# A change to a kernel

A Trainium2 kernel in raw Bass. Each change is traced through the code before it is run; then its result is given, and at the end why.

## The inputs

From the reference program:

~~~python
kernel_name = 'mk_perceiver_d1_seqx_r4_1a2707'
~~~

The reference program's inputs, by name, type and shape:

~~~text
x: float32 [4, 256, 256]
ctx_768: float32 [4, 4096, 192]
L0_xattn_wq: float32 [256, 256]
L0_xattn_bq: float32 [256]
L0_xattn_wk: float32 [256, 192]
L0_xattn_bk: float32 [256]
L0_xattn_wv: float32 [256, 192]
L0_xattn_bv: float32 [256]
L0_xattn_wo: float32 [256, 256]
L0_xattn_bo: float32 [256]
L0_attn_w_qkv: float32 [256, 768]
L0_attn_b_qkv: float32 [768]
L0_attn_w_out: float32 [256, 256]
L0_attn_b_out: float32 [256]
L0_ffn_Wr: float32 [256, 16]
L0_ffn_br: float32 [16]
L0_ffn_W1: float32 [16, 256, 1024]
L0_ffn_b1: float32 [16, 1024]
L0_ffn_W2: float32 [16, 1024, 256]
L0_ffn_b2: float32 [16, 256]
~~~

## The kernel

This version passes the check below. Parts that the changes do not touch are left out, as marked.

~~~python
from contextlib import ExitStack
import numpy as np
import concourse.bass as bass
from concourse import mybir
F32 = mybir.dt.float32
BF16 = mybir.dt.bfloat16
F32R = mybir.dt.float32r
U32 = mybir.dt.uint32
I32 = mybir.dt.int32
ACT = mybir.ActivationFunctionType
ALU = mybir.AluOpType
AX_X = mybir.AxisListType.X
P = 128
BATCH, SEQ, EMB = 4, 256, 256
KV, CTX = 4096, 192
HEADS, HD = 16, 16
TOK = BATCH * SEQ
TT = TOK // P
BT = SEQ // P
KE = EMB // P
# ... lines 21 to 30 left out
K_AT, Q_AT = (0, HD, NEG + NP), (0, HD, NEG + NP)
# ... lines 32 to 34 left out
ROOT_BITS = float(0x5F3759DF)
INVERSE_BITS = float(0x7EF311C7)
# ... lines 37 to 40 left out
H = P // 2
FULL, SPLIT = 17, 7
TILES = FULL + SPLIT
LAST = GROUPS - 1
# ... lines 45 to 52 stand in the diff
def split(j):
    return ORDER[j] >= FULL
def split_no(j):
    return sum(split(i) for i in range(j))
# ... lines 57 to 84 left out
LEAD_PIECES, FIRST_AT = lead_pieces()
FIRST_AT.update((2 * j - 23, [("v", 0, j)]) for j in range(12, KT // 2))
ONES_AT = {-33: 0, -27: 2, -21: 4}
S_BANKS = (0, 2)
# ... lines 89 to 95 stand in the diff
X_BANK, O_BANK = 6, 7
TOK_BANKS = (X_BANK, 0)
class Tally:
    def __init__(self, sem):
        self.sem, self.n = sem, 0
    def up(self):
        self.n += 1
        return self.sem
# ... lines 104 to 122 left out
    b, at = divmod(n + KT, NG * KT)
# ... lines 124 to 126 left out
    g, at = divmod(n + KT, KT)
    if at == KT - 3 and 0 <= g < GROUPS:
        jobs.append(("neg", g))
    g, at = divmod(n - KT, KT)
# ... lines 131 to 147 left out
        after = {job[0] for job in side_jobs(n + 1)} if n + 1 < STEPS else set()
# ... lines 149 to 174 left out
        self.nc, self.at = nc, at
    def tile(self, name, shape, dt=F32):
        n = int(np.prod(shape))
        size = (n * (2 if dt == BF16 else 4) + 31) // 32 * 32
        v = self.nc.alloc_sbuf_tensor_at(name, [P, n], dt, offset=self.at)[:, :]
        self.at += size
        assert self.at <= self.nc.sbuf_usable_end, (name, self.at)
        if len(shape) == 2:
            v = v.rearrange("p (a b) -> p a b", a=shape[0])
        elif len(shape) == 3:
            v = v.rearrange("p (a b c) -> p a b c", a=shape[0], b=shape[1])
        return v
def build(nc, a, out, scratch):
    ctx = ExitStack()
    with ctx:
        def semaphore(name):
            return ctx.enter_context(nc.semaphore(name))
        def semaphores(*names):
            return [semaphore(n) for n in names]
        psum = ctx.enter_context(nc.psum_tensor("psum", [P, 8 * CH], F32))
        def bank(i, n=1):
            return psum[:, i * CH:(i + n) * CH]
        sp_all = Space(nc, (nc.sbuf_base + 31) // 32 * 32)
        x = sp_all.tile("x", (TT, EMB))
        identf = sp_all.tile("identf", (P,))
# ... lines 200 to 254 left out
        xn3 = s3.tile("xn3", (TT, EMB))
# ... lines 256 to 262 left out
        row_no = s3.tile("row_no", (P,))
# ... lines 264 to 268 left out
        before = s3.tile("before", (P,), BF16)
# ... lines 270 to 283 left out
        both = s3.tile("both", (TT, BANKS), BF16)
# ... lines 285 to 316 left out
        s4 = Space(nc, routed)
# ... lines 318 to 342 left out
        placesf = s4.tile("placesf", (2, 2 * TT))
        in_tile = s4.tile("in_tile", (2 * TT, TILES))
        at_tile = s4.tile("at_tile", (2 * TT, TILES + 2 * LATE), F32R)
        gate_hi = s4.tile("gate_hi", (TT, 2), F32R)
        gate_lo = s4.tile("gate_lo", (TT, 2), F32R)
        late_parts = s4.tile("late_parts", (2 * LATE,))
        late_gate = s4.tile("late_gate", (LATE,))
        late_at = s4.tile("late_at", (LATE, TT))
        at_row = s4.tile("at_row", (2 * TT, P), F32R)
        spare = s4.tile("spare", (TILES,))
        second = s4.tile("second", (TILES,))
        from_row = s4.tile("from_row", (TILES,), U32)
        to_row = s4.tile("to_row", (TILES,), U32)
        w1s = [s4.tile(f"w1s{i}", (KE, HID)) for i in range(RING)]
        w2s = [s4.tile(f"w2s{i}", (HC, EMB)) for i in range(RING)]
        b1s = [s4.tile(f"b1s{i}", (HC,)) for i in range(RING)]
        xin = [s4.tile(f"xin{i}", (EMB,)) for i in range(XRING)]
        xTt = [s4.tile(f"xTt{i}", (KE, P)) for i in range(2)]
        hid = [s4.tile(f"hid{i}", (HC, P)) for i in range(2)]
# ... lines 362 to 367 stand in the diff
        ld_ctx = [semaphore(f"ld_ctx{c}") for c in range(NCH // 2)]
        ld_k = [semaphore(f"ld_k{i}") for i in range(FIRST_QUADS - 1)]
        ld_duo = [semaphore(f"ld_duo{i}") for i in range(2)]
        st_qk, pool_lo = semaphores("st_qk", "pool_lo")
# ... lines 372 to 397 left out
        pe_count, pe_rank, dve_owns, pe_owner, dve_owner, dve_atrow, pe_pair, dve_from, dve_to, pool_gate = semaphores(
            "pe_count", "pe_rank", "dve_owns", "pe_owner", "dve_owner", "dve_atrow", "pe_pair", "dve_from", "dve_to", "pool_gate")
        ld_w12 = [semaphore(f"ld_w12{i}") for i in range(RING)]
        ld_x = [semaphore(f"ld_x{i}") for i in range(XRING)]
        pe_x, dve_xT, pe_up, act_h, dve_h, pe_y, dve_y = semaphores(
            "pe_x", "dve_xT", "pe_up", "act_h", "dve_h", "pe_y", "dve_y")
        pe_third, dve_third, dve_root3, pool_rows3 = semaphores(
            "pe_third", "dve_third", "dve_root3", "pool_rows3")
        dve_attile, pool_attile = semaphores("dve_attile", "pool_attile")
        act_raw, dve_raw, pe_hid, pool_ends0 = semaphores("act_raw", "dve_raw", "pe_hid", "pool_ends0")
        st_y = [semaphore(f"st_y{i}") for i in range(YRING)]
        pe_gT, act_gT, pe_b2, dve_b2, dve_out, st_o = semaphores(
            "pe_gT", "act_gT", "pe_b2", "dve_b2", "dve_out", "st_o")
        ld_y = [semaphore(f"ld_y{b}") for b in range(BATCH)]
        st_zero, dve_late, dve_chosen, pe_late = semaphores("st_zero", "dve_late", "dve_chosen", "pe_late")
        pe_lategate = semaphore("pe_lategate")
# ... lines 414 to 429 left out
        def load_q(e, g):
# ... lines 431 to 436 left out
            for s in range(3):
                for i in range(2):
                    at = hg % 2 * 64 + i * 32
                    dst = queries[g % 3][64 * i + Q_AT[s]:64 * i + Q_AT[s] + HD].bitcast(F32)
# ... lines 441 to 444 left out
                    e.dma_start(dst, src).then_inc(ld_q[g % 3], 16)
        block = ctx.enter_context(nc.Block())
        @block.tensor
        def _(e):
# ... lines 449 to 775 left out
            def early(j):
                dst = bank(M_BANKS[j % 2])
# ... lines 778 to 841 left out
            def keep_busy(n, to):
                for _ in range(n):
                    e.matmul(bank(to)[:, 0:P], identb, identb, start=True, stop=True)
# ... lines 845 to 857 left out
            for i in range(1, PAIRS):
# ... lines 859 to 868 left out
                elif i == QK_AT:
                    for m in range(2 * KE):
                        qk_half(1, m, bank(m)).then_inc(pe_half, 1)
                elif i == V_AT:
# ... lines 873 to 889 left out
            keep_busy(6, L3_BANKS[1])
# ... lines 891 to 897 left out
            keep_busy(26, T3_BANKS[1])
            turn3(3)
            turn3(2)
            keep_busy(6, T3_BANKS[0])
# ... lines 902 to 911 left out
            keep_busy(28, 5)
# ... lines 913 to 918 left out
            keep_busy(40, 5)
            e.wait_ge(pool_gate, 1)
            e.matmul(bank(6)[:, 0:P], gate.rearrange("p t e -> p (t e)"), identf, start=True, stop=True).then_inc(pe_gT, 1)
            e.wait_ge(dve_owns, 1)
# ... lines 923 to 950 stand in the diff
                for n in loads:
                    e.wait_ge(ld_w12[n % RING], 48 * (n // RING + 1))
# ... lines 953 to 960 stand in the diff
                        e.wait_ge((act_h, dve_h)[hb], j - 1)
                    dst = bank(2 * (j % 2) + hb)
                    if split(j):
                        for k in range(KE):
                            for half in range(2):
                                rows = slice(half * H, half * H + H)
                                i = e.matmul(dst[rows], xTt[j % 2][:, k, rows], w1s[w[half]][:, k, hb * CH:(hb + 1) * CH],
                                             start=(k == 0), stop=(k == KE - 1))
                    else:
                        for q in range(HC // 2):
                            hc = hb * (HC // 2) + q
                            for k in range(KE):
                                i = e.matmul(dst[:, q * P:(q + 1) * P], w1s[w[0]][:, k, hc * P:(hc + 1) * P], xTt[j % 2][:, k],
                                             start=(k == 0), stop=(k == KE - 1))
                    i.then_inc(pe_up, 1)
            def turn_hidden(j):
                for hb in range(2):
                    e.wait_ge((act_raw, dve_raw)[hb], split_no(j) + 1)
                    for q in range(HC // 2):
                        at = (hb * (HC // 2) + q) * P
                        i = e.transpose(bank(2 * (j % 2) + hb)[:, q * P:(q + 1) * P], hid_raw[:, at:at + P], identf)
                    i.then_inc(pe_hid, 1)
            def down(j):
# ... lines 984 to 987 left out
                dst = bank(4 + j % 2)[:, 0:EMB]
                for hc in range(HC):
                    if hc == HC // 2:
                        e.wait_ge(dve_h, j + 1)
                    if split(j):
                        for half in range(2):
                            rows = slice(half * H, half * H + H)
                            i = e.matmul(dst[rows], hid[j % 2][:, hc, rows], w2s[w[half]][:, hc],
                                         start=(hc == 0), stop=(hc == HC - 1))
                    else:
                        i = e.matmul(dst, hid[j % 2][:, hc], w2s[w[0]][:, hc], start=(hc == 0), stop=(hc == HC - 1))
# ... lines 999 to 1008 stand in the diff
                    turn_hidden(s - 1)
            def to_tokens(i, late):
                t = e.matmul(bank(i // 2)[:, i % 2 * EMB:(i % 2 + 1) * EMB], at_row[:, late * TT + i].bitcast(F32),
                             yout[(TILES - LATE + late) % YRING], start=(late == 0), stop=(late == LATE - 1))
                if i % 2 and late == LATE - 1:
                    t.then_inc(pe_late, 1)
            e.wait_ge(dve_chosen, 4 * LATE)
            e.wait_ge(dve_y, TILES - 1)
            to_tokens(0, 0)
            to_tokens(2, 0)
            e.wait_ge(dve_y, TILES)
            for i in range(TT):
                for late in range(LATE):
# ... lines 1022 to 1024 left out
        def _(e):
# ... lines 1026 to 1029 left out
            def key_ones(place):
                for hh in range(2):
                    e.activation(keys[:, hh, place:place + 2],
                                 identf[:, 0:1].rearrange("p (a b) -> p a b", a=1).broadcast_to([P, 2, CH]),
# ... lines 1034 to 1039 left out
            def empty(job):
# ... lines 1041 to 1049 left out
                elif kind == "k":
# ... lines 1051 to 1056 left out
                elif kind == "kk":
# ... lines 1058 to 1062 left out
                elif kind == "v":
# ... lines 1064 to 1086 left out
            def ocopy(g):
# ... lines 1088 to 1090 left out
                e.activation(o_raw, bank(O_BANK)[:, 0:SEQ], ACT.Copy).then_inc(act_ocopy, 1)
            def ocopy2(p):
# ... lines 1093 to 1095 left out
                e.activation(o_raw2[2 if p == PAIRS - 1 else p % 2], bank(O_BANK)[:, 0:SEQ], ACT.Copy).then_inc(act_ocopy2, 1)
# ... lines 1097 to 1134 left out
            def neg_rows(p):
# ... lines 1136 to 1138 left out
                e.activation(neg_rows2[p % 2], bank(X_BANK)[:, 0:SEQ], ACT.Copy).then_inc(x_free, 1)
            def half(n):
# ... lines 1141 to 1148 left out
                else:
                    t = n - 3 * KE
                    i = e.activation(vals2_of[:, TT // 2 + t, :, 0:HD],
                                     bank(t)[:, 0:EMB].rearrange("p (h w) -> p h w", w=HD), ACT.Copy)
# ... lines 1153 to 1162 left out
            def row3():
                i = upper[0]
                e.wait_ge(dve_root3, 2)
                e.activation(xn3[:, i], x[:, i], ACT.Identity, scale=rstd[:, i:i + 1], bias=sq[:, i:i + 1]).then_inc(act_rows, 1)
            upper = range(TT // 2, TT)
            def turned3(b, n):
                e.wait_ge(pe_t3, n)
                e.activation(xT3[b].rearrange("p k t -> p (k t)"), bank(T3_BANKS[b]), ACT.Copy).then_inc(act_t3, 1)
# ... lines 1171 to 1174 left out
            def close_rest():
# ... lines 1176 to 1180 left out
                e.dma_start(total2[p // 2 % 2][rows],
                            raw[HD::32].rearrange("p (o t) -> p o t", o=1).broadcast_to([GH, HD, SEQ])).then_inc(land, 16)
# ... lines 1183 to 1201 left out
            turned3(1, 2)
            row3()
            turned3(3, 3)
            turned3(2, 4)
# ... lines 1206 to 1211 stand in the diff
                if split(j):
                    n = split_no(j)
                    if n:
                        e.wait_ge(pe_hid, 2 * n)
                    e.activation(hid_raw[:, 0:CH], src, ACT.Copy).then_inc(act_raw, 1)
# ... lines 1217 to 1225 left out
            by_pair = scratch["rows_y"][0:2 * TOK].rearrange("(c p i) e -> p c i e", c=2, i=TT)
            for i in range(YRING):
                e.wait_ge(st_y[i], y_stored(i, TILES - LATE))
            for b in range(BATCH):
                e.dma_start(picked[:, TT + b * BT:TT + (b + 1) * BT], by_pair[:, 1, b * BT:(b + 1) * BT]).then_inc(
                    ld_y[b], 16)
        @block.vector
        def _(e):
            own = Tally(dve_seq)
            def statistics(tiles):
# ... lines 1236 to 1243 left out
                e.tensor_scalar(half_var[:, sl], mv[:, sl, 1], EPS, -0.5, ALU.add, ALU.mult).then_inc(own.up(), 1)
            def root_first(tiles):
# ... lines 1246 to 1248 left out
                e.tensor_scalar(r.bitcast(I32), v.bitcast(I32), -0.5, ROOT_BITS, ALU.mult, ALU.add).then_inc(own.up(), 1)
                e.wait_ge(dve_seq, own.n)
                e.tensor_tensor(c, r, r, ALU.mult).then_inc(own.up(), 1)
                e.wait_ge(dve_seq, own.n)
                e.scalar_tensor_tensor(c, c, 2.0 * CUBE, h, ALU.mult, ALU.mult).then_inc(own.up(), 1)
                e.wait_ge(dve_seq, own.n)
                e.scalar_tensor_tensor(c, c, 1.25 / CUBE, c, ALU.add, ALU.mult).then_inc(own.up(), 1)
            def root_rest(tiles, last=None):
# ... lines 1257 to 1259 left out
                e.scalar_tensor_tensor(r, c, 1.875, r, ALU.add, ALU.mult).then_inc(own.up(), 1)
                e.wait_ge(dve_seq, own.n)
                e.tensor_tensor(c, r, r, ALU.mult).then_inc(own.up(), 1)
                e.wait_ge(dve_seq, own.n)
                e.tensor_tensor(c, c, h, ALU.mult).then_inc(own.up(), 1)
                e.wait_ge(dve_seq, own.n)
                e.scalar_tensor_tensor(r, c, 1.5, r, ALU.add, ALU.mult).then_inc(last if last else own.up(), 1)
# ... lines 1267 to 1269 left out
            def apply(xn, tiles, done):
                e.wait_ge(dve_seq, own.n)
                for i in tiles:
                    e.tensor_scalar(xn[:, i], x[:, i], mv[:, i, 0:1], rstd[:, i:i + 1],
                                    ALU.subtract, ALU.mult).then_inc(done, 1)
# ... lines 1275 to 1315 left out
            def guess(u):
# ... lines 1317 to 1320 left out
                e.tensor_scalar(inverse.bitcast(I32), total.bitcast(I32), -1.0, INVERSE_BITS, ALU.mult, ALU.add).then_inc(dve_guess, 1)
# ... lines 1322 to 1357 left out
            def add_third(qt):
# ... lines 1359 to 1361 left out
                e.tensor_tensor(x[:, i], bank(W_BANKS[qt])[:, 0:EMB], x[:, i], ALU.add).then_inc(dve_third, 1)
            def add_out2(b):
# ... lines 1364 to 1366 left out
                e.tensor_tensor(rows, bank(X_BANK).rearrange("p (t c) -> p t c", t=BT), rows, ALU.add).then_inc(x_free, 1)
            def add_last():
# ... lines 1369 to 1371 left out
                e.tensor_tensor(rows, bank(X_BANK).rearrange("p (t c) -> p t c", t=BT), rows, ALU.add).then_inc(x_free, 1)
                e.wait_ge(x_free, X_NO["out"] + 1)
            def add_last2():
                for qt in range(BT):
# ... lines 1376 to 1378 left out
                    e.tensor_tensor(x[:, i], bank(L3_BANKS[qt])[:, 0:EMB], x[:, i], ALU.add).then_inc(dve_lastx, 1)
# ... lines 1380 to 1415 left out
            e.scalar_tensor_tensor(sq[:, BT:], mv[:, BT:, 0], -1.0, rstd[:, BT:], ALU.mult, ALU.mult).then_inc(dve_root1, 1)
# ... lines 1417 to 1451 left out
            def logits(part):
# ... lines 1453 to 1455 left out
                e.tensor_tensor(logit[:, part * TT // 2:(part + 1) * TT // 2],
                                bank((X_BANK, O_BANK)[part])[:, 0:TT // 2 * BANKS].rearrange("p (t e) -> p t e", t=TT // 2),
                                over_tiles(br, TT // 2), ALU.add).then_inc(own.up(), 1)
            def choose(part):
# ... lines 1460 to 1470 left out
                for c in range(2):
                    e.tensor_tensor(hot[c][:, sl], over_tiles(bank_no, nt), over_banks(idxf[:, sl, c], nt),
                                    ALU.is_equal).then_inc(own.up(), 1)
                e.wait_ge(dve_seq, own.n)
                e.tensor_tensor(both[:, sl], hot[0][:, sl], hot[1][:, sl], ALU.add).then_inc(dve_both, 1)
# ... lines 1476 to 1519 left out
            e.scalar_tensor_tensor(sq[:, shifted], mv[:, shifted, 0], -1.0, rstd[:, shifted], ALU.mult, ALU.mult).then_inc(dve_root3, 1)
# ... lines 1521 to 1525 left out
            e.tensor_tensor(less, logit, top8[:, :, 0:1].broadcast_to([P, TT, BANKS]), ALU.subtract).then_inc(dve_sub, 1)
            e.tensor_tensor(less2, top8[:, :, 0:2], top8[:, :, 0:1].broadcast_to([P, TT, 2]), ALU.subtract).then_inc(dve_sub, 1)
            e.wait_ge(pe_count, 1)
            counts = bank(4)[:, 0:BANKS]
            e.tensor_tensor(filled, counts.rearrange("p (k e) -> p k e", k=1).broadcast_to([P, 2, BANKS]),
                            round_up.rearrange("p (k e) -> p k e", e=1).broadcast_to([P, 2, BANKS]),
                            ALU.add).then_inc(own.up(), 1)
# ... lines 1533 to 1539 left out
            for n, d in enumerate((1, 2, 4, 8)):
                dst = ends[n % 2]
                e.wait_ge(dve_seq, own.n)
                e.tensor_tensor(dst[:, :, BANKS:], src[:, :, BANKS:], src[:, :, BANKS - d:2 * BANKS - d],
                                ALU.add).then_inc(own.up(), 1)
                src = dst
# ... lines 1546 to 1548 left out
                elif n == 2:
                    e.reciprocal(prec, psumr).then_inc(own.up(), 1)
                elif n == 3:
                    e.tensor_tensor(gates, prob2, prec.rearrange("p (t o) -> p t o", o=1).broadcast_to([P, TT, 2]),
                                    ALU.mult).then_inc(dve_gates, 1)
            last_tile = src[:, :, BANKS:]
            e.tensor_tensor(halves, own_tiles[:, 1], own_tiles[:, 0], ALU.subtract).then_inc(own.up(), 1)
            e.tensor_scalar_mul(own_rows, own_tiles[:, 0], float(P)).then_inc(own.up(), 1)
            e.wait_ge(dve_seq, own.n - 2)
            e.tensor_tensor(start, last_tile, own_tiles, ALU.subtract).then_inc(own.up(), 1)
            e.tensor_scalar(ends_row, last_tile[:, 0], float(P), None, ALU.mult).then_inc(own.up(), 1)
            e.wait_ge(dve_seq, own.n - 1)
            e.tensor_tensor(back, start[:, 1], start[:, 0], ALU.subtract).then_inc(own.up(), 1)
            e.tensor_scalar_mul(start_row, start[:, 0], float(P)).then_inc(own.up(), 1)
            e.wait_ge(dve_seq, own.n - 1)
            e.tensor_scalar(twice, back, 2.0, -float(2 * SPLIT - 1), ALU.mult, ALU.add).then_inc(own.up(), 1)
            e.tensor_tensor(half_of, halves, bank_no, ALU.mult).then_inc(own.up(), 1)
            e.wait_ge(dve_seq, own.n - 1)
            e.tensor_tensor(back, back, twice, ALU.max).then_inc(own.up(), 1)
            e.scalar_tensor_tensor(owns[0], start_row, place_row[:, 0:1], bank_no, ALU.is_le, ALU.mult).then_inc(own.up(), 1)
            e.wait_ge(dve_seq, own.n - 1)
            e.tensor_scalar(leap, back, -float(H), float(H * (PLACES - 1)), ALU.mult, ALU.add).then_inc(own.up(), 1)
            e.scalar_tensor_tensor(owns[1], ends_row, place_row[:, 0:1], bank_no, ALU.is_le, ALU.mult).then_inc(own.up(), 1)
            e.scalar_tensor_tensor(owns[2], back, place_back[:, 0:1], half_of, ALU.is_equal, ALU.mult).then_inc(own.up(), 1)
# ... lines 1573 to 1576 left out
            e.tensor_tensor(owns[0], owns[0], owns[2], ALU.add).then_inc(own.up(), 1)
# ... lines 1578 to 1582 left out
            e.tensor_tensor(slot_of, rank, over_tiles(start_row), ALU.add).then_inc(own.up(), 1)
            e.wait_ge(dve_seq, own.n - 1)
            e.scalar_tensor_tensor(past, past, 0.0, over_tiles(leap), ALU.is_ge, ALU.mult).then_inc(own.up(), 1)
            e.wait_ge(pe_owner, 1)
            e.tensor_copy(owner[0:1], bank(2)[0:1, 0:len(LOADS)]).then_inc(dve_owner, 1)
            e.wait_ge(dve_seq, own.n)
            e.tensor_tensor(slot_of, slot_of, past, ALU.add).then_inc(own.up(), 1)
            e.wait_ge(dve_seq, own.n)
            e.tensor_tensor(selected, slot_of.rearrange("p t e -> p (t e)").rearrange("p (c n) -> p c n", c=1).broadcast_to(
                [P, 2, TT * BANKS]), hots.rearrange("p c t e -> p c (t e)"), ALU.mult).then_inc(own.up(), 1)
            e.wait_ge(dve_seq, own.n)
            e.tensor_reduce(slotf, selected.rearrange("p c (t e) -> p (c t) e", e=BANKS), AX_X, ALU.add).then_inc(own.up(), 1)
            e.wait_ge(dve_seq, own.n)
            e.tensor_copy(slot_i, slotf).then_inc(own.up(), 1)
            e.wait_ge(dve_seq, own.n)
            e.tensor_scalar(places[:, 0], slot_i, 7, None, ALU.logical_shift_right).then_inc(own.up(), 1)
            e.tensor_scalar(places[:, 1], slot_i, P - 1, None, ALU.bitwise_and).then_inc(own.up(), 1)
# ... lines 1600 to 1613 stand in the diff
            e.wait_ge(dve_seq, own.n)
            e.scalar_tensor_tensor(second, pair, -1.0, second, ALU.add, ALU.subtract).then_inc(own.up(), 1)
            e.wait_ge(dve_seq, own.n)
            e.tensor_scalar_max(from_row, second, 0.0).then_inc(dve_from, 1)
            e.scalar_tensor_tensor(spare, pair, 0.0, spare_no, ALU.is_equal, ALU.mult).then_inc(own.up(), 1)
            e.wait_ge(dve_seq, own.n)
            e.scalar_tensor_tensor(to_row, pair, -1.0, spare, ALU.add, ALU.add).then_inc(dve_to, 1)
            for i in range(TT // 2):
                e.wait_ge(pe_b2, i + 1)
                rows = x[:, 2 * i:2 * i + 2]
                e.tensor_tensor(rows, bank(B2_BANKS[i]).rearrange("p (t c) -> p t c", t=2), rows, ALU.add).then_inc(dve_b2, 1)
            at = [P, LATE, TT]
# ... lines 1626 to 1639 stand in the diff
                if split_no(j):
                    e.wait_ge(pe_hid, 2 * split_no(j))
                e.tensor_copy(hid_raw[:, CH:], bank(2 * (j % 2) + 1)).then_inc(dve_raw, 1)
            def hidden(j):
                if split(j):
                    e.wait_ge(pe_hid, 2 * split_no(j) + 2)
                else:
                    e.wait_ge(pe_up, 2 * j + 2)
                if j > 1:
                    e.wait_ge(pe_y, j - 1)
                for q in range(HC // 2):
                    hc = HC // 2 + q
                    for half in range(2 if split(j) else 1):
                        cols = slice(half * H, half * H + H) if split(j) else slice(0, P)
                        i = e.tensor_scalar(hid[j % 2][:, hc, cols], bank(2 * (j % 2) + 1)[:, q * P:(q + 1) * P][:, cols],
                                            b1s[load_of(j, half) % RING][:, hc:hc + 1], 0.0, ALU.add, ALU.max)
                i.then_inc(dve_h, 1)
            def result(j):
# ... lines 1658 to 1660 left out
                if j < TILES - LATE:
                    e.tensor_copy(yout[j % YRING], bank(4 + j % 2)[:, 0:EMB]).then_inc(dve_y, 1)
                else:
                    late = j - (TILES - LATE)
                    e.wait_ge(dve_late, 2)
                    e.tensor_scalar(yout[j % YRING], bank(4 + j % 2)[:, 0:EMB], late_gate[:, late:late + 1], None,
                                    ALU.mult).then_inc(dve_y, 1)
            def choose(late, part):
                e.wait_ge(dve_late, 1)
                at = [P, BT, P]
                some = slice(part * BT, part * BT + BT)
                e.tensor_tensor(at_row[:, late * TT:(late + 1) * TT][:, some],
                                late_at[:, late, some].rearrange("p (n o) -> p n o", o=1).broadcast_to(at),
                                row_no.rearrange("p (o r) -> p o r", o=1).broadcast_to(at), ALU.is_equal).then_inc(dve_chosen, 1)
            def weigh(b):
                e.wait_ge(ld_y[b], 32)
                for c in range(2):
                    for i in range(b * BT, (b + 1) * BT):
                        if c:
                            e.wait_ge(dve_seq, own.n - BT + 1)
                        e.scalar_tensor_tensor(x[:, i], picked[:, c * TT + i], gates[:, i, c:c + 1], x[:, i],
                                               ALU.mult, ALU.add).then_inc(own.up(), 1)
            def late_rows(b):
                e.wait_ge(pe_late, b + 1)
                e.wait_ge(dve_seq, own.n)
                rows = x[:, b * BT:(b + 1) * BT]
# ... lines 1687 to 1693 stand in the diff
                if s == TILES + 1:
                    weigh(0)
                    weigh(1)
                if s >= 2:
                    result(s - 2)
                if 1 <= s < TILES + 1 and split(s - 1):
                    hidden(s - 1)
                if 8 <= s < 8 + 4 * LATE:
# ... lines 1702 to 1708 left out
        def _(e):
# ... lines 1710 to 1770 left out
            def norm(u):
                o = o_close[:, u % KE]
                e.wait_ge(dve_guess, u + 1)
                for _ in range(3):
                    e.tensor_tensor(error, total, inverse, ALU.mult).then_inc(own.up(), 1)
                    e.wait_ge(pool_seq, own.n)
                    e.tensor_scalar(error, error, -1.0, 2.0, ALU.mult, ALU.add).then_inc(own.up(), 1)
                    e.wait_ge(pool_seq, own.n)
                    e.tensor_tensor(inverse, inverse, error, ALU.mult).then_inc(own.up(), 1)
                    e.wait_ge(pool_seq, own.n)
                e.tensor_tensor(o, o, inverse, ALU.mult).then_inc(pool_omul, 1)
                e.wait_ge(pool_omul, u + 1)
                e.tensor_scalar_add(o, o, bv[:, u % KE:u % KE + 1]).then_inc(pool_norm, 1)
            def add_out(b):
                e.wait_ge(act_s, done(("out", b)))
                rows = x[:, b * BT:(b + 1) * BT]
                e.tensor_tensor(rows, rows, otmp, ALU.add).then_inc(pool_xadd, 1)
            def add_bias(tiles, bias):
                for i in tiles:
                    e.tensor_tensor(x[:, i], x[:, i], bias, ALU.add).then_inc(pool_bias, 1)
# ... lines 1791 to 1796 left out
            e.tensor_copy(identb, identf).then_inc(pool_identb, 1)
# ... lines 1798 to 1849 left out
            def norm_two(u):
                o = o_close2[u // KE % 2][:, u % KE]
                e.wait_ge(dve_rec2, u + 1)
                e.tensor_tensor(o, o, inverse2, ALU.mult).then_inc(pool_omul2, 1)
# ... lines 1854 to 1857 left out
            for u in range(WIDE // 2):
# ... lines 1859 to 1862 left out
                if u in (KE * (BATCH - 1) - 2, KE * (BATCH - 1) - 1):
                    e.wait_ge(dve_root3, 1)
                    half = (u - KE * (BATCH - 1) + 2) * BT
                    for i in range(half, half + BT):
                        e.tensor_scalar(xn3[:, i], x[:, i], mv[:, i, 0:1], rstd[:, i:i + 1],
                                        ALU.subtract, ALU.mult).then_inc(pool_rows3, 1)
# ... lines 1869 to 1871 left out
            e.tensor_tensor(gate, hot[0], gates[:, :, 0:1].broadcast_to([P, TT, BANKS]), ALU.mult).then_inc(own.up(), 1)
            e.tensor_tensor(gtmp, hot[1], gates[:, :, 1:2].broadcast_to([P, TT, BANKS]), ALU.mult).then_inc(own.up(), 1)
            e.wait_ge(pool_seq, own.n)
            e.tensor_tensor(gate, gate, gtmp, ALU.add).then_inc(pool_gate, 1)
# ... lines 1876 to 1879 left out
            e.wait_ge(dve_attile, 1)
            for half in range(2):
                some = slice(half * TT, half * TT + TT)
                e.tensor_tensor(at_tile[:, some, 0:TILES], in_tile[:, some],
                                pair_no[:, some].rearrange("p (n o) -> p n o", o=1).broadcast_to([P, TT, TILES]),
                                ALU.mult).then_inc(pool_attile, 1)
            at = [P, 2, TT, LATE]
            for part, values in enumerate((gate_hi, gate_lo)):
                columns = slice(TILES + part * LATE, TILES + (part + 1) * LATE)
                e.tensor_tensor(at_tile[:, :, columns].rearrange("p (c t) n -> p c t n", c=2),
                                in_tile[:, :, FULL - LATE:FULL].rearrange("p (c t) n -> p c t n", c=2),
# ... lines 1891 to 1914 stand in the diff
        def _(e):
            def scatter_pair(f, c, part, landed):
                to = slot(4 * f + 2 * c)
                for i in range(2):
# ... lines 1919 to 1929 left out
            def store_quad(f):
                g, c = f // 2, f % 2 * 4
                for part in range(2):
                    e.wait_ge((split_high, split_low)[part], f + 1)
                    for i in range(2):
                        src = (key_high, key_low)[part][64 * i:64 * i + 64]
                        e.dma_start(scratch[("k_high", "k_low")[part]][g * 64:g * 64 + 64, (c + 2 * i) * CH:(c + 2 * i + 2) * CH],
                                    src.rearrange("p c k -> p (c k)").bitcast(F32)).then_inc(st_qk, 16)
            def store_two(q, part):
# ... lines 1939 to 1941 left out
                e.dma_start(scratch[("k_high", "k_low")[part]][at:at + P, 2 * p * CH:(2 * p + 2) * CH],
                            (key_high, key_low)[part].rearrange("p c k -> p (c k)").bitcast(F32)).then_inc(st_qk, 16)
            def load_duo(d):
# ... lines 1945 to 1952 left out
                for s in range(3):
                    for i in range(2):
                        at = 64 * i + K_AT[s]
                        row = g * 64 + 32 * i
                        e.dma_start(keys[at:at + HD, :, to:to + 2].bitcast(F32),
                                    scratch[("k_high", "k_low")[K_PART[s]]][row:row + 32, 2 * p * CH:(2 * p + 2) * CH]).then_inc(ld_duo[d % 2], 16)
# ... lines 1959 to 1961 left out
            def close_up(g, raw, dst, beside):
# ... lines 1963 to 1966 left out
                for j in range(GH):
                    if g == GROUPS + WIDE - 1 and j == GH - 1:
                        return
                    e.dma_start(dst[rows.start + HD * j:rows.start + HD * (j + 1), hg // 2],
                                raw[32 * j:32 * j + HD]).then_inc(ld_o[g % 2], 16)
                e.dma_start(beside[rows], raw[HD::32].rearrange("p (o t) -> p o t", o=1).broadcast_to([GH, HD, SEQ])).then_inc(ld_o[g % 2], 16)
            e.dma_start(x[:, 0:BT], a["x"][:, 0:BT]).then_inc(ld_tok0, 16)
            e.dma_start(identf, a["identf"]).then_inc(ld_const, 16)
# ... lines 1975 to 1985 left out
            for n in range(-LEAD, STEPS):
                if n == 4 - LEAD:
                    load_q(e, 1)
                    for dst, src in ((wo, "woT"), (bv, "bv"), (bo_bc, "bo"), (bk_two, "bk_two")):
                        e.dma_start(dst, a[src]).then_inc(ld_w, 16)
                for job in side_jobs(n - 2):
# ... lines 1992 to 1996 left out
                    elif job == ("q", KE - 1):
                        load_q(e, 2)
                        e.wait_ge(pool_q, KE + 1)
                        for name, src in (("q_high", query_high), ("q_low", query_low)):
                            e.dma_start(scratch[name].rearrange("(k p) t -> p k t", p=P), src.bitcast(F32)).then_inc(st_qk, 16)
# ... lines 2002 to 2021 left out
            for dst, src in ((wqkv, "w_qkv"), (bqkv, "b_qk"), (bo2, "b_out"), (hmask, "hmask"), (wmask, "wmask"),
                             (bv2, "b_v"), (wo2, "w_out")):
                e.dma_start(dst, a[src]).then_inc(ld_b, 16)
            e.wait_ge(act_ocopy, GROUPS)
            close_up(LAST, o_raw, o_close, total)
            for dst, src in ((wr, "Wr"), (br, "br"), (b2, "b2"), (bank_no, "bank_no"),
                             (round_up, "round_up"), (place_row, "place_row"), (place_back, "place_back"), (tile_no, "tile_no"),
                             (row_no, "row_no"), (pair_no, "pair_no"), (spare_no, "spare_no"), (before_f, "before"),
                             (eighths, "eighths")):
                e.dma_start(dst, a[src]).then_inc(ld_c, 16)
            e.dma_start(scratch["rows_y"][0:2 * TOK].rearrange("(c p) e -> p c e", p=P),
                        a["zeros"].rearrange("p (o e) -> p o e", o=1).broadcast_to([P, 2 * TT, EMB])).then_inc(st_zero, 16)
# ... lines 2034 to 2040 left out
            for part in range(2):
# ... lines 2042 to 2047 left out
                e.dma_start(scratch["rows_x"].rearrange("(p i) e -> p i e", i=TT)[:, sl], xn3[:, sl]).then_inc(st_rows, 16)
            def load_weights(n):
                i, j = n % RING, LOADS[n][1]
                if n >= RING:
                    e.wait_ge(pe_y, LOADS[n - RING][1] + 1)
# ... lines 2053 to 2059 stand in the diff
                e.dma_start(b1s[i], a["b1"][bass.ds(owns, 1)].rearrange("o p k -> p (o k)")).then_inc(ld_w12[i], 16)
            e.wait_ge(dve_owner, 1)
            for n in range(len(LOADS)):
                load_weights(n)
            by_pair = scratch["rows_y"][0:2 * TOK].rearrange("(c p i) e -> p c i e", c=2, i=TT)
            for i in range(YRING):
                e.wait_ge(st_y[i], y_stored(i, TILES - LATE))
            for b in range(BATCH):
                e.dma_start(picked[:, b * BT:(b + 1) * BT], by_pair[:, 0, b * BT:(b + 1) * BT]).then_inc(ld_y[b], 16)
# ... lines 2069 to 2072 left out
def layouts(i):
# ... lines 2074 to 2087 left out
    def spread(v):
        return np.ascontiguousarray(np.broadcast_to(v, (P,) + v.shape))
# ... lines 2090 to 2141 left out
def kernel(**inputs):
# ... lines 2143 to 2150 left out
    scratch = {}
    for name, n in (("rows_x", TOK), ("rows_y", 2 * TOK + TILES * P)):
        scratch[name] = nc.dram_tensor(name, (n, EMB), F32, kind="Internal").ap()
    for name, n, width in (("k_high", GROUPS * 64, KV), ("k_low", GROUPS * 64, KV), ("q_high", KE * P, TOK), ("q_low", KE * P, TOK)):
        scratch[name] = nc.dram_tensor(name, (n, width), F32, kind="Internal").ap()
# ... lines 2156 to 2158 left out
~~~

## The check

Each version is built for the chip and then run in the instruction-level simulator with its race detector on. The run must end, and the outputs must be finite and agree with the reference within bounds. A version can fail by a data race, a semaphore race, a deadlock, NaN or inf, wrong values, a read of memory that it has not written, or a refusal by the build. The simulator fills memory that was never written with NaN and refuses most reads of bytes that still belong to an earlier tile. The race detector takes semaphore waits and drains, with what follows from them, as order. Queue order serves between TensorE's matmuls and transposes, except in the row-tile case below; on another engine it does not order a compute instruction's write after an earlier compute instruction's read, whatever the distance. It also counts as data races, when nothing orders them, two engines on one PSUM bank and 32-partition quadrant, reads included; two matmuls from different row tiles of one tiling mode into one bank and quadrant; and two Pool instructions in which different Q7 cores both read or both write the same 16 partitions, the cores being counted from each operand's start partition. A wait on an engine's compute instruction covers its earlier compute instructions. Most reads of SBUF or PSUM bytes last written under another tensor's name are refused, padding included.

## Change 1, to the kernel above

~~~diff
--- before.py
+++ after.py
@@ -45,8 +45,9 @@
 PAIRS = BATCH * NG
 RING, XRING, YRING = 6, 5, 3
 LATE = 2
+NEAR = 2
 PLACES = 2 * TILES
-ORDER = [t for _s in range(SPLIT) for t in (2 * _s, 2 * _s + 1, FULL + _s)] + list(range(2 * SPLIT, FULL))
+ORDER = [0, 1] + [t for _s in range(SPLIT - 1) for t in (2 * _s + 2, 2 * _s + 3, FULL + _s)] + [FULL - 3, TILES - 1, FULL - 2, FULL - 1]
 LOADS = [(2 * _t + _h, _j) for _j, _t in enumerate(ORDER) for _h in range(1 if _t < FULL else 2)]
 def load_of(j, half=0):
     return LOADS.index((2 * ORDER[j] + half, j))
@@ -89,7 +90,7 @@
 T3_BANKS = (4, 5, 0, 1)
 BACK_BANK = 1
 L3_BANKS = (2, 3)
-B2_BANKS = (6, 7, 0, 1)
+B2_BANKS = (4, 7, 2, 3)
 M_BANKS = (4, 5, 6)
 LEAD_BANKS = (4, 6)
 W_BANKS = (4, 5)
@@ -362,6 +363,10 @@
         hid_raw = s4.tile("hid_raw", (HID,))
         yout = [s4.tile(f"yout{i}", (EMB,)) for i in range(YRING)]
         picked = s4.tile("picked", (2 * TT, EMB))
+        near = picked.rearrange("p a b -> p (a b)")[:, 0:NEAR * TT * P].rearrange("p (s i r) -> p s i r", s=NEAR, i=TT)
+        row_up = s4.tile("row_up", (2 * TT,))
+        near_row = s4.tile("near_row", (NEAR, 2 * TT))
+        near_at = s4.tile("near_at", (NEAR, TT))
         dve_seq, pool_seq = semaphores("dve_seq", "pool_seq")
         ld_tok0, ld_tok1, ld_const, ld_wk, ld_wq, ld_wv, ld_w, ld_b, ld_c = semaphores(
             "ld_tok0", "ld_tok1", "ld_const", "ld_wk", "ld_wq", "ld_wv", "ld_w", "ld_b", "ld_c")
@@ -923,28 +928,44 @@
             e.matmul(bank(2)[0:1, 0:len(LOADS)], ownerf, identf[:, 0:len(LOADS)], start=True, stop=True).then_inc(pe_owner, 1)
             e.wait_ge(act_gT, 1)
             for i in range(TT // 2):
+                if B2_BANKS[i] == 2:
+                    e.wait_ge(dve_owner, 1)
                 rows = slice(i * 2 * BANKS, (i + 1) * 2 * BANKS)
                 e.matmul(bank(B2_BANKS[i]), gT[rows], b2[rows], start=True, stop=True).then_inc(pe_b2, 1)
-            keep_busy(30, 5)
+            keep_busy(58, 5)
+            def near_rows(j):
+                e.wait_ge(dve_attile, j + 2)
+                for k in range(KE):
+                    at = (j * KE + k) * P
+                    for i in range(TT):
+                        t = e.matmul(bank(6)[:, at:at + P], xn3[:, i, k * P:(k + 1) * P], near[:, j, i],
+                                     start=(i == 0), stop=(i == TT - 1))
+                t.then_inc(pe_gT, 1)
+            near_rows(0)
             for n in range(2 * TT):
                 e.wait_ge(pool_attile, n // TT + 1)
                 e.wait_ge(dve_atrow, n // TT + 1)
                 i = e.matmul(bank(5)[:, 0:TILES], at_row[:, n], at_tile[:, n, 0:TILES], start=(n == 0), stop=(n == 2 * TT - 1))
             i.then_inc(pe_pair, 1)
-            e.wait_ge(pool_attile, 4)
-            for n in range(2 * TT):
-                i = e.matmul(bank(4)[:, P:P + 2 * LATE], at_row[:, n], at_tile[:, n, TILES:], start=(n == 0), stop=(n == 2 * TT - 1))
-            i.then_inc(pe_lategate, 1)
-            keep_busy(56, 3)
+            near_rows(1)
+            def late_gates():
+                e.wait_ge(pool_attile, 4)
+                for n in range(2 * TT):
+                    i = e.matmul(bank(5)[:, P:P + 2 * LATE], at_row[:, n], at_tile[:, n, TILES:],
+                                 start=(n == 0), stop=(n == 2 * TT - 1))
+                i.then_inc(pe_lategate, 1)
             def turn(j):
                 dst = bank(6 + j % 2)[:, 0:KE * P]
-                e.wait_ge(ld_x[j % XRING], 16 * (j // XRING + 1))
-                if j > 1:
-                    e.wait_ge(dve_xT, j - 1)
+                q = j - NEAR
+                e.wait_ge(ld_x[q % XRING], 16 * (q // XRING + 1))
+                if q > 1:
+                    e.wait_ge(dve_xT, q - 1)
+                elif q == 1:
+                    e.wait_ge(dve_b2, 2)
                 else:
-                    e.wait_ge(dve_b2, j + 1)
+                    e.wait_ge(act_gT, 1 + NEAR)
                 for k in range(KE):
-                    i = e.transpose(dst[:, k * P:(k + 1) * P], xin[j % XRING][:, k * P:(k + 1) * P], identf)
+                    i = e.transpose(dst[:, k * P:(k + 1) * P], xin[q % XRING][:, k * P:(k + 1) * P], identf)
                 i.then_inc(pe_x, 1)
             def weights(j):
                 loads = [load_of(j, half) for half in range(2 if split(j) else 1)]
@@ -953,8 +974,11 @@
                 return [n % RING for n in loads]
             def up(j):
                 w = weights(j)
-                e.wait_ge(dve_xT, j + 1)
-                if j < 2:
+                if j < NEAR:
+                    e.wait_ge(act_gT, j + 2)
+                else:
+                    e.wait_ge(dve_xT, j - NEAR + 1)
+                if j == 1:
                     e.wait_ge(dve_b2, TT // 2)
                 for hb in range(2):
                     if j > 1:
@@ -999,10 +1023,14 @@
                 i.then_inc(pe_y, 1)
             e.wait_ge(dve_from, 1)
             for s in range(TILES + 2):
-                if s < TILES:
+                if NEAR < s < TILES:
                     turn(s)
                 if 1 <= s < TILES + 1:
                     up(s - 1)
+                if s == 1:
+                    late_gates()
+                if s == NEAR:
+                    turn(s)
                 if s >= 2:
                     down(s - 2)
                 if 1 <= s < TILES + 1 and split(s - 1):
@@ -1206,6 +1234,10 @@
             probs()
             e.wait_ge(pe_gT, 1)
             e.activation(gT, bank(6)[:, 0:P], ACT.Copy).then_inc(act_gT, 1)
+            for j in range(NEAR):
+                e.wait_ge(pe_gT, j + 2)
+                e.activation(xTt[j].rearrange("p k t -> p (k t)"), bank(6)[:, j * KE * P:(j + 1) * KE * P],
+                             ACT.Copy).then_inc(act_gT, 1)
             for j in range(TILES):
                 src = bank(2 * (j % 2))
                 e.wait_ge(pe_up, 2 * j + 1)
@@ -1600,14 +1632,29 @@
             e.wait_ge(dve_seq, own.n)
             e.tensor_copy(placesf, places).then_inc(own.up(), 1)
             e.wait_ge(dve_seq, own.n)
+            e.tensor_scalar_add(row_up, placesf[:, 1], 1.0).then_inc(own.up(), 1)
             at = [P, 2 * TT, TILES]
             e.tensor_tensor(in_tile, placesf[:, 0].rearrange("p (n o) -> p n o", o=1).broadcast_to(at),
                             tile_no.rearrange("p (o t) -> p o t", o=1).broadcast_to(at), ALU.is_equal).then_inc(dve_attile, 1)
             at = [P, TT, P]
+            e.wait_ge(dve_seq, own.n)
+            for j in range(NEAR):
+                e.scalar_tensor_tensor(near_row[:, j], placesf[:, 0], float(ORDER[j]), row_up,
+                                       ALU.is_equal, ALU.mult).then_inc(own.up(), 1)
+            e.wait_ge(dve_seq, own.n)
+            for j in range(NEAR):
+                e.scalar_tensor_tensor(near_at[:, j], near_row[:, j, 0:TT], -1.0, near_row[:, j, TT:2 * TT],
+                                       ALU.add, ALU.add).then_inc(own.up(), 1)
+            def find_near(j):
+                e.tensor_tensor(near[:, j], near_at[:, j].rearrange("p (n o) -> p n o", o=1).broadcast_to(at),
+                                row_no.rearrange("p (o r) -> p o r", o=1).broadcast_to(at), ALU.is_equal).then_inc(dve_attile, 1)
+            e.wait_ge(dve_seq, own.n)
+            find_near(0)
             for half in range(2):
                 some = slice(half * TT, half * TT + TT)
                 e.tensor_tensor(at_row[:, some], placesf[:, 1, some].rearrange("p (n o) -> p n o", o=1).broadcast_to(at),
                                 row_no.rearrange("p (o r) -> p o r", o=1).broadcast_to(at), ALU.is_equal).then_inc(dve_atrow, 1)
+            find_near(1)
             e.wait_ge(pe_pair, 1)
             pair = bank(5)[:, 0:TILES]
             e.tensor_scalar(second, pair, TOK + 0.5, float(TOK), ALU.is_gt, ALU.mult).then_inc(own.up(), 1)
@@ -1626,14 +1673,14 @@
             e.scalar_tensor_tensor(late_at, second[:, FULL - LATE:FULL].rearrange("p (n o) -> p n o", o=1).broadcast_to(at),
                                    1.0 / TT, eighths.rearrange("p (o i) -> p o i", o=1).broadcast_to(at),
                                    ALU.mult, ALU.subtract).then_inc(dve_late, 1)
-            e.wait_ge(pe_lategate, 1)
-            e.tensor_copy(late_parts, bank(4)[:, P:P + 2 * LATE]).then_inc(own.up(), 1)
-            e.wait_ge(dve_seq, own.n)
-            e.tensor_tensor(late_gate, late_parts[:, 0:LATE], late_parts[:, LATE:2 * LATE], ALU.add).then_inc(dve_late, 1)
+            def late_weights():
+                e.wait_ge(pe_lategate, 1)
+                e.tensor_copy(late_parts, bank(5)[:, P:P + 2 * LATE]).then_inc(own.up(), 1)
+                e.wait_ge(dve_seq, own.n)
+                e.tensor_tensor(late_gate, late_parts[:, 0:LATE], late_parts[:, LATE:2 * LATE], ALU.add).then_inc(dve_late, 1)
             def turned(j):
-                e.wait_ge(pe_x, j + 1)
-                if j > 1:
-                    e.wait_ge(pe_up, 2 * j - 2)
+                e.wait_ge(pe_x, j - NEAR + 1)
+                e.wait_ge(pe_up, 2 * j - 2)
                 e.tensor_copy(xTt[j % 2].rearrange("p k t -> p (k t)"), bank(6 + j % 2)[:, 0:KE * P]).then_inc(dve_xT, 1)
             def raw(j):
                 e.wait_ge(pe_up, 2 * j + 2)
@@ -1687,7 +1734,9 @@
                 e.tensor_tensor(rows, bank(b).rearrange("p (t c) -> p t c", t=BT), rows, ALU.add).then_inc(dve_out, 1)
             e.wait_ge(dve_b2, TT // 2)
             for s in range(TILES + 2):
-                if s < TILES:
+                if s == NEAR:
+                    late_weights()
+                if NEAR <= s < TILES:
                     turned(s)
                 if 1 <= s < TILES + 1:
                     (raw if split(s - 1) else hidden)(s - 1)
@@ -1891,24 +1940,25 @@
                                 values.bitcast(F32).rearrange("p t (c o) -> p c t o", o=1).broadcast_to(at),
                                 ALU.mult).then_inc(pool_attile, 1)
             def load_rows(j):
-                if j >= XRING:
-                    e.wait_ge(pe_x, j - XRING + 1)
-                e.indirect_dma_start(xin[j % XRING], None, scratch["rows_x"],
+                q = j - NEAR
+                if q >= XRING:
+                    e.wait_ge(pe_x, q - XRING + 1)
+                e.indirect_dma_start(xin[q % XRING], None, scratch["rows_x"],
                                      bass.IndirectOffsetOnAxis(ap=from_row[:, ORDER[j]:ORDER[j] + 1], axis=0)).then_inc(
-                    ld_x[j % XRING], 16)
+                    ld_x[q % XRING], 16)
             def store_rows(j):
                 e.wait_ge(dve_y, j + 1)
                 e.indirect_dma_start(scratch["rows_y"], bass.IndirectOffsetOnAxis(ap=to_row[:, ORDER[j]:ORDER[j] + 1], axis=0),
                                      yout[j % YRING], None).then_inc(st_y[j % YRING], 16)
             e.wait_ge(dve_from, 1)
             e.wait_ge(st_rows, 32)
-            for j in range(3):
+            for j in range(NEAR, NEAR + 3):
                 load_rows(j)
             e.wait_ge(dve_to, 1)
             e.wait_ge(st_zero, 16)
             for s in range(TILES + 2 - LATE):
-                if s + 3 < TILES:
-                    load_rows(s + 3)
+                if s + NEAR + 3 < TILES:
+                    load_rows(s + NEAR + 3)
                 if s >= 2:
                     store_rows(s - 2)
         @block.sync
@@ -2053,7 +2103,7 @@
                 if n == 2:
                     e.wait_ge(dve_from, 1)
                 elif n == 3:
-                    e.wait_ge(ld_x[1], 16)
+                    e.wait_ge(ld_x[0], 16)
                 owns = e.value_load(owner[0:1, n:n + 1], min_val=0, max_val=BANKS - 1)
                 e.dma_start(w1s[i], a["W1"][bass.ds(owns, 1)].rearrange("o p k n -> p (o k) n")).then_inc(ld_w12[i], 16)
                 e.dma_start(w2s[i], a["W2"][bass.ds(owns, 1)].rearrange("o p k n -> p (o k) n")).then_inc(ld_w12[i], 16)
~~~

### Trace

1. The diff, hunk by hunk.
- `NEAR = 2` and a new `ORDER` of 24 tiles.
- `B2_BANKS` goes from (6, 7, 0, 1) to (4, 7, 2, 3).
- New SBUF: `near` (a view of `picked`), `row_up`, `near_row`, `near_at`.
- PE: a `dve_owner` wait before bank 2, `keep_busy(58, 5)`, and `near_rows` into bank 6 counted on `pe_gT`. Late gates move from bank 4 to bank 5 and run later. `turn` and `up` are re-indexed with waits on `act_gT`, and the loop order changes.
- ACT: two copies bank 6 -> `xTt[j]`, counted on `act_gT`.
- DVE: `row_up`, `near_row`, `near_at`, `find_near`; `late_weights` is postponed; `turned` is re-indexed.
- Pool: `load_rows` starts at tile 2. Sync: load 3 waits for `ld_x[0]`.

2. `ORDER`. The list is 0, 1, then for _s = 0..5 (2_s+2, 2_s+3, 17+_s), giving 2..13 and 17..22, then 14, 23, 15, 16. That is 24 distinct tiles. The last two are 15 and 16, matching `second[:, FULL - LATE:FULL]`, and neither is split. Splits fall at positions 4, 7, 10, 13, 16, 19 and 21. No two are adjacent, and `hid_raw` keeps its sequence by the `pe_hid`, `act_raw` and `dve_raw` counts. This closes.

3. `near` values. `near_row[:, j]` is (tile == ORDER[j]) * (row + 1). `near_at` sums the two choices minus 1, so it is the row, or -1 when neither choice is in that tile. `find_near` compares this with `row_no`, giving a one-hot [128 tokens, 8, 128 rows]. The matmul with `xn3[:, i, k*P:(k+1)*P]` stationary then yields [features, rows], the layout that `xTt[j][:, k]` needs. Both operands are F32. `row_up` is covered by the `dve_seq` wait placed after `in_tile`, and each later stage has its own wait. `near` takes 2*8*128 = 2048 of the 4096 elements in `picked`, under the same tensor name. The final DMA into `picked` follows `st_y`, long after PE has read `near`. The new tiles add 64 + 128 + 64 = 256 bytes per partition; the total cannot be formed from the printed lines.

4. Counts on `dve_attile`. `in_tile` makes 1, `find_near(0)` 2, `find_near(1)` 3. PE waits `e.wait_ge(dve_attile, j + 2)`, that is 2 and 3, and Pool waits 1. One engine raises it, so each threshold has one meaning. `at` is still [P, TT, P] at both `find_near` calls. This closes.

5. `pe_gT` becomes 1 (gates), 2, 3, and ACT waits for 1, 2, 3. `act_gT` becomes 1, 2, 3, and `up(0)` waits 2, `up(1)` 3, `turn(2)` 3. The first write of bank 6 by `near_rows(0)` follows `e.wait_ge(act_gT, 1)`, so the gate copy out of bank 6 has finished.

6. Does the second `near_rows` meet ACT in bank 6? `near_rows(0)` fills columns 0 to 255 and raises `pe_gT` to 2. ACT then runs `e.activation(xTt[0]..., bank(6)[:, 0:256], ACT.Copy).then_inc(act_gT, 1)`. PE meanwhile runs the pair matmuls and then `near_rows(1)`, which writes `bank(6)[:, 256:512]`. Its only wait is `dve_attile >= 3`.
The pair loop waits for `pool_attile` 1 and 2 and `dve_atrow` 1 and 2. `find_near(1)` on DVE follows `at_row`, whose inputs are `placesf` and `row_no`. Pool's products wait for `dve_attile` 1. None of these follows the first ACT copy. PE's only later waits on it are `act_gT` 2 in `up(0)` and 3 in `turn(2)`, both after `near_rows(1)`.
The columns are disjoint, but the bank and all four quadrants are shared. The Trainium skill, on PSUM, says a TensorE write and a ScalarE read of the same bank and quadrant collide even at disjoint columns, and that the guard must be by bank and quadrant. The 16 pair matmuls between them are time, not order. This stays open as a race.

7. Bank 5 is next: it holds the pair, and `late_gates` now writes `bank(5)[:, P:P + 2 * LATE]`. DVE reads `pair = bank(5)[:, 0:TILES]` several times. `tensor_scalar_max(from_row, ...)` raises `dve_from`. After it DVE still reads `pair` in the `spare` instruction and in `scalar_tensor_tensor(to_row, pair, ...)`, which raises `dve_to`.
On PE, after `e.wait_ge(dve_from, 1)`, trip s = 0 does nothing. Trip s = 1 runs `up(0)` and then `late_gates()`. `up(0)` waits for `ld_w12` and `act_gT` 2; the condition is now `if j == 1`, so it no longer waits for `dve_b2`. `late_gates` waits for `pool_attile` 4. Loads 0 and 1 follow `dve_owner`, and the Pool products follow gate parts and `in_tile`. None of these follows `dve_to`. The write to bank 5 is therefore unordered with the last two pair reads by DVE. The old code kept late gates in bank 4, so this sharing is new. This is a second race of the same kind.

8. The B2 banks. Bank 4 was read as `counts`, long before on DVE. Bank 2 held the owner row and now waits for `dve_owner`. `up(0)` writes banks 0 and 1, which B2 no longer uses. `up(1)` writes 2 and 3 after `dve_b2` 4. `down(0)` on bank 4 comes after `up(1)`, and so after `dve_b2` 4. `turn(3)` uses bank 7 with q = 1 and waits `dve_b2` 2, the add for bank 7. `turn(2)` on bank 6 waits `act_gT` 3. These close.

9. Ring counts. `turn(2)` uses `xin[0]` with `ld_x[0]` 16; q = 5 waits `ld_x[0]` 32. `load_rows` for q = 5 waits `pe_x` 1; the last, j = 23, is q = 21 and waits `pe_x` 17. `turned(2)` waits `pe_x` 1 and `pe_up` 2, so `up(0)` has released `xTt[0]`; `turned(23)` waits `pe_x` 22, the total.

10. Deadlock. DVE's `late_weights` at s = 2 needs `pe_lategate`, raised by PE at s = 1 after `up(0)`, which needs only weights and ACT's copy. Sync's load 3 needs `ld_x[0]`, which Pool issues after `dve_from`. PE's bank 2 wait needs `dve_owner`, raised after `pe_owner`, which precedes it on PE. No cycle appears.

11. Weighing. The arithmetic, counts and rings hold. Two PSUM sharings are left without an order: `near_rows(1)` against ACT's first copy in bank 6, and `late_gates` against the last pair reads in bank 5. No schedule supplies the missing wait, and the check counts such pairs by bank and quadrant. The bank 6 pair comes first in program order. The forecast is a data race.

Verdict before the run: it fails with a data race (chance of passing: 4 in 100).

### Result

The version failed with a data race.

~~~text
PsumBankConflict: PSUM bank conflict (core 0): Activation READ(psum) and the earlier PE WRITE(psum) both use PSUM bank 6, partitions 0-31, and nothing orders them: the earlier instruction is PE instruction #7988 and engine Activation is only synchronized with PE instructions through #7970.
Prior Instruction I-11027 :  PE Matmult out=[dt.float32@psum_set+3328:[[4096, 128], [1, 128]]] in=[dt.float32@picked_241_set+1152:[[4096, 128], [1, 128]], dt.float32@xn3_101_set+256:[[2048, 128], [1, 128]]] start_tensor_calc=False stop_tensor_calc=False tile_size=(128, 128) tile_position=(0, 0) 
Current Instruction I-14195 : ACT Activation wait:S[pe_gT]>=2 out=[dt.float32@xTt0_233_set:[[256, 128], [1, 256]]] in=[dt.float32@psum_set+3072:[[4096, 128], [1, 256]], 0, 1, 0] func=ActivationFunctionType.Copy  update:S[act_gT]++1
~~~

## Trying a fix

Step 6 found it: PE #7988 is the second matmul of `near_rows(1)`, and ACT's `pe_gT` 2 copy is synchronized only through #7970, the end of `near_rows(0)`. `near_rows` needs `act_gT` at `j + 1`. Step 7's bank 5 sharing needs `dve_to` in `late_gates`.

~~~diff
--- before.py
+++ after.py
@@ -936,4 +936,5 @@
             def near_rows(j):
                 e.wait_ge(dve_attile, j + 2)
+                e.wait_ge(act_gT, j + 1)
                 for k in range(KE):
                     at = (j * KE + k) * P
@@ -951,4 +952,5 @@
             def late_gates():
                 e.wait_ge(pool_attile, 4)
+                e.wait_ge(dve_to, 1)
                 for n in range(2 * TT):
                     i = e.matmul(bank(5)[:, P:P + 2 * LATE], at_row[:, n], at_tile[:, n, TILES:],
~~~

`act_gT` 2 marks the end of ACT's first copy, so `near_rows(1)` follows it; that copy needs only `pe_gT` 2, raised earlier. `dve_to` 1 follows both remaining `pair` reads and comes before `late_weights` on DVE, so no cycle forms. `up(2)` waits for `dve_xT` 1, which puts the bank 5 read before `down(1)`. The counts are unchanged. The remaining risk is a hidden overlap or reader in left-out lines, so passing is likely. Chance of passing: 82 in 100.

The patched version passed the check.

The run confirms that two waits are enough for the check; the patched version was not run on a chip. The patch cures the bank 6 fault. No run tested the `dve_to` hunk alone, so its need rests on the code. The patch gives up the overlap of `near_rows(1)` with ACT's first copy; for `near_rows(0)` the added wait repeats one already passed. The printed code shows no further place to mend.

## Why change 1 failed

The order has to be kept by bank and quadrant, as the check and the Trainium skill's PSUM page both count; disjoint columns do not help.

Before the change, bank 6 passed from the gate copy to the B2 product behind `act_gT` 1, and then to `turn(0)` behind `dve_b2` 1. The late gates had bank 4, away from the pair that DVE was still reading in bank 5.

By the same page, such an overlap raises `PSUM_COLLISION`, and the colliding read mostly gets wrong data, so the results on a chip would be at risk whenever the two overlap in time.

The trace in hindsight. The forecast was right, and step 6 decided it.

One slip there: "PE's only later waits on it are `act_gT` 2 in `up(0)` and 3 in `turn(2)`". `up(1)` also waits for `act_gT` 3 (j + 2 with j = 1). It too comes after `near_rows(1)`, so the finding stands.

Recounted and right: the 256 bytes, the split positions, the `pe_x` values 1, 17 and 22, and the 16 pair matmuls.

Step 7's bank 5 race was not reported, since the run stopped first; the patched version adds the `dve_to` wait. Step 7's words on Pool's gate parts rest partly on left-out lines.

To carry over. When two products are packed into different columns of one PSUM bank and another engine evacuates the first, check that PE's write of the second is ordered against that read: either the write waits for the read, or the read waits for the write. The conflict is counted by bank and quadrant.
